# Narrower first and last batch tiles: several steps packed per PSUM slot, product groups of varying size, and plan, gather pacing and semaphore counts reworked to match

A Trainium2 kernel in raw Bass, reviewed for correctness before it was run.

## The reference

~~~python
import numpy as np
import jax
import jax.numpy as jnp
def _softmax(x, axis=-1):
    return jax.nn.softmax(x, axis=axis)
def _gelu(x):
    return jax.nn.gelu(x, approximate=True)
def _silu(x):
    return jax.nn.silu(x)
def _sigmoid(x):
    return jax.nn.sigmoid(x)
def _layernorm(x, axis=-1, eps=1e-05):
    m = jnp.mean(x, axis=axis, keepdims=True)
    v = jnp.var(x, axis=axis, keepdims=True)
    return (x - m) / jnp.sqrt(v + eps)
def _scatter_add(tgt, idx, src, axis=0):
    return tgt.at[idx].add(src)
def _segment_sum(src, seg, n):
    return jax.ops.segment_sum(src, seg, n)
kernel_name = 'mk_dlrm_tower_d1_rec_r8_a5f555'
def setup_inputs(seed: int=0):
    np.random.seed(seed)
    _w = jnp.asarray
    def _rec_inputs():
        import jax
        import jax.numpy as jnp
        _tk = jax.random.key(seed)
        dense_ctx = jax.random.normal(jax.random.fold_in(_tk, 190), (2048, 16), jnp.float32)
        ids = jnp.stack([jax.random.randint(jax.random.fold_in(_tk, 200 + f), (2048,), 0, v, jnp.int32) for f, v in enumerate([1000, 125000, 1250, 12500, 12500, 1250, 1000, 1000, 12500, 12500, 125000, 12500, 125000, 12500, 1250, 1000, 1250, 1250, 12500, 1000, 12500, 1000, 1000, 1000, 1000, 1000, 1250, 1250, 1000, 1000, 1000, 1000])], axis=1)
        tbl_0 = 0.05 * jax.random.normal(jax.random.fold_in(_tk, 500 + 0), (1000, 64), jnp.float32)
        tbl_1 = 0.05 * jax.random.normal(jax.random.fold_in(_tk, 500 + 1), (125000, 64), jnp.float32)
        tbl_2 = 0.05 * jax.random.normal(jax.random.fold_in(_tk, 500 + 2), (1250, 64), jnp.float32)
        tbl_3 = 0.05 * jax.random.normal(jax.random.fold_in(_tk, 500 + 3), (12500, 64), jnp.float32)
        tbl_4 = 0.05 * jax.random.normal(jax.random.fold_in(_tk, 500 + 4), (12500, 64), jnp.float32)
        tbl_5 = 0.05 * jax.random.normal(jax.random.fold_in(_tk, 500 + 5), (1250, 64), jnp.float32)
        tbl_6 = 0.05 * jax.random.normal(jax.random.fold_in(_tk, 500 + 6), (1000, 64), jnp.float32)
        tbl_7 = 0.05 * jax.random.normal(jax.random.fold_in(_tk, 500 + 7), (1000, 64), jnp.float32)
        tbl_8 = 0.05 * jax.random.normal(jax.random.fold_in(_tk, 500 + 8), (12500, 64), jnp.float32)
        tbl_9 = 0.05 * jax.random.normal(jax.random.fold_in(_tk, 500 + 9), (12500, 64), jnp.float32)
        tbl_10 = 0.05 * jax.random.normal(jax.random.fold_in(_tk, 500 + 10), (125000, 64), jnp.float32)
        tbl_11 = 0.05 * jax.random.normal(jax.random.fold_in(_tk, 500 + 11), (12500, 64), jnp.float32)
        tbl_12 = 0.05 * jax.random.normal(jax.random.fold_in(_tk, 500 + 12), (125000, 64), jnp.float32)
        tbl_13 = 0.05 * jax.random.normal(jax.random.fold_in(_tk, 500 + 13), (12500, 64), jnp.float32)
        tbl_14 = 0.05 * jax.random.normal(jax.random.fold_in(_tk, 500 + 14), (1250, 64), jnp.float32)
        tbl_15 = 0.05 * jax.random.normal(jax.random.fold_in(_tk, 500 + 15), (1000, 64), jnp.float32)
        tbl_16 = 0.05 * jax.random.normal(jax.random.fold_in(_tk, 500 + 16), (1250, 64), jnp.float32)
        tbl_17 = 0.05 * jax.random.normal(jax.random.fold_in(_tk, 500 + 17), (1250, 64), jnp.float32)
        tbl_18 = 0.05 * jax.random.normal(jax.random.fold_in(_tk, 500 + 18), (12500, 64), jnp.float32)
        tbl_19 = 0.05 * jax.random.normal(jax.random.fold_in(_tk, 500 + 19), (1000, 64), jnp.float32)
        tbl_20 = 0.05 * jax.random.normal(jax.random.fold_in(_tk, 500 + 20), (12500, 64), jnp.float32)
        tbl_21 = 0.05 * jax.random.normal(jax.random.fold_in(_tk, 500 + 21), (1000, 64), jnp.float32)
        tbl_22 = 0.05 * jax.random.normal(jax.random.fold_in(_tk, 500 + 22), (1000, 64), jnp.float32)
        tbl_23 = 0.05 * jax.random.normal(jax.random.fold_in(_tk, 500 + 23), (1000, 64), jnp.float32)
        tbl_24 = 0.05 * jax.random.normal(jax.random.fold_in(_tk, 500 + 24), (1000, 64), jnp.float32)
        tbl_25 = 0.05 * jax.random.normal(jax.random.fold_in(_tk, 500 + 25), (1000, 64), jnp.float32)
        tbl_26 = 0.05 * jax.random.normal(jax.random.fold_in(_tk, 500 + 26), (1250, 64), jnp.float32)
        tbl_27 = 0.05 * jax.random.normal(jax.random.fold_in(_tk, 500 + 27), (1250, 64), jnp.float32)
        tbl_28 = 0.05 * jax.random.normal(jax.random.fold_in(_tk, 500 + 28), (1000, 64), jnp.float32)
        tbl_29 = 0.05 * jax.random.normal(jax.random.fold_in(_tk, 500 + 29), (1000, 64), jnp.float32)
        tbl_30 = 0.05 * jax.random.normal(jax.random.fold_in(_tk, 500 + 30), (1000, 64), jnp.float32)
        tbl_31 = 0.05 * jax.random.normal(jax.random.fold_in(_tk, 500 + 31), (1000, 64), jnp.float32)
        _rk = jax.random.fold_in(_tk, 7)
        W_top1 = 0.0428746 * jax.random.normal(jax.random.fold_in(_tk, 801), (544, 512), jnp.float32)
        W_top2 = 0.0441942 * jax.random.normal(jax.random.fold_in(_tk, 802), (512, 256), jnp.float32)
        W_top3 = 0.0625 * jax.random.normal(jax.random.fold_in(_tk, 803), (256, 1), jnp.float32)
        b_top1 = jnp.zeros((512,), jnp.float32)
        b_top2 = jnp.zeros((256,), jnp.float32)
        return (dense_ctx, ids, tbl_0, tbl_1, tbl_2, tbl_3, tbl_4, tbl_5, tbl_6, tbl_7, tbl_8, tbl_9, tbl_10, tbl_11, tbl_12, tbl_13, tbl_14, tbl_15, tbl_16, tbl_17, tbl_18, tbl_19, tbl_20, tbl_21, tbl_22, tbl_23, tbl_24, tbl_25, tbl_26, tbl_27, tbl_28, tbl_29, tbl_30, tbl_31, W_top1, b_top1, W_top2, b_top2, W_top3)
    dense_ctx, ids, tbl_0, tbl_1, tbl_2, tbl_3, tbl_4, tbl_5, tbl_6, tbl_7, tbl_8, tbl_9, tbl_10, tbl_11, tbl_12, tbl_13, tbl_14, tbl_15, tbl_16, tbl_17, tbl_18, tbl_19, tbl_20, tbl_21, tbl_22, tbl_23, tbl_24, tbl_25, tbl_26, tbl_27, tbl_28, tbl_29, tbl_30, tbl_31, W_top1, b_top1, W_top2, b_top2, W_top3 = _rec_inputs()
    def _L0_rec_setup():
        import jax, jax.numpy as jnp
        import numpy as np
        B, F, D = (512, 32, 64)
        II, JJ = np.triu_indices(F, k=1)
        P = II.shape[0]
        key = jax.random.key(seed)
        kx, kk = jax.random.split(key)
        x = jax.random.normal(kx, (B, F, D), dtype=jnp.float32)
        kernels = jax.random.normal(kk, (P, D, D), dtype=jnp.float32) * 0.001
        return {'x': x, 'kernels': kernels}
    _L0_rec_all = _L0_rec_setup()
    _L0_rec_in = {k: v for k, v in _L0_rec_all.items() if k in ('kernels',)}
    del _L0_rec_all
    return {'dense_ctx': dense_ctx, 'ids': ids, 'tbl_0': tbl_0, 'tbl_1': tbl_1, 'tbl_2': tbl_2, 'tbl_3': tbl_3, 'tbl_4': tbl_4, 'tbl_5': tbl_5, 'tbl_6': tbl_6, 'tbl_7': tbl_7, 'tbl_8': tbl_8, 'tbl_9': tbl_9, 'tbl_10': tbl_10, 'tbl_11': tbl_11, 'tbl_12': tbl_12, 'tbl_13': tbl_13, 'tbl_14': tbl_14, 'tbl_15': tbl_15, 'tbl_16': tbl_16, 'tbl_17': tbl_17, 'tbl_18': tbl_18, 'tbl_19': tbl_19, 'tbl_20': tbl_20, 'tbl_21': tbl_21, 'tbl_22': tbl_22, 'tbl_23': tbl_23, 'tbl_24': tbl_24, 'tbl_25': tbl_25, 'tbl_26': tbl_26, 'tbl_27': tbl_27, 'tbl_28': tbl_28, 'tbl_29': tbl_29, 'tbl_30': tbl_30, 'tbl_31': tbl_31, 'W_top1': W_top1, 'b_top1': b_top1, 'W_top2': W_top2, 'b_top2': b_top2, 'W_top3': W_top3, 'L0_rec_kernels': _L0_rec_in['kernels']}
def reference(dense_ctx, ids, tbl_0, tbl_1, tbl_2, tbl_3, tbl_4, tbl_5, tbl_6, tbl_7, tbl_8, tbl_9, tbl_10, tbl_11, tbl_12, tbl_13, tbl_14, tbl_15, tbl_16, tbl_17, tbl_18, tbl_19, tbl_20, tbl_21, tbl_22, tbl_23, tbl_24, tbl_25, tbl_26, tbl_27, tbl_28, tbl_29, tbl_30, tbl_31, W_top1, b_top1, W_top2, b_top2, W_top3, L0_rec_kernels):
    import jax
    import jax.numpy as jnp
    def _L0_rec_ref(x, kernels):
        import jax, jax.numpy as jnp
        import numpy as np
        B, F, D = (512, 32, 64)
        II, JJ = np.triu_indices(F, k=1)
        P = II.shape[0]
        z = jnp.sum(x, axis=-1)
        xi = x[:, II, :]
        xj = x[:, JJ, :]
        outer = jnp.einsum('bpd,pde,bpe->bp', xi, kernels, xj)
        return jnp.concatenate([z, outer], axis=1)
    e = jnp.stack([tbl_0[ids[:, 0]], tbl_1[ids[:, 1]], tbl_2[ids[:, 2]], tbl_3[ids[:, 3]], tbl_4[ids[:, 4]], tbl_5[ids[:, 5]], tbl_6[ids[:, 6]], tbl_7[ids[:, 7]], tbl_8[ids[:, 8]], tbl_9[ids[:, 9]], tbl_10[ids[:, 10]], tbl_11[ids[:, 11]], tbl_12[ids[:, 12]], tbl_13[ids[:, 13]], tbl_14[ids[:, 14]], tbl_15[ids[:, 15]], tbl_16[ids[:, 16]], tbl_17[ids[:, 17]], tbl_18[ids[:, 18]], tbl_19[ids[:, 19]], tbl_20[ids[:, 20]], tbl_21[ids[:, 21]], tbl_22[ids[:, 22]], tbl_23[ids[:, 23]], tbl_24[ids[:, 24]], tbl_25[ids[:, 25]], tbl_26[ids[:, 26]], tbl_27[ids[:, 27]], tbl_28[ids[:, 28]], tbl_29[ids[:, 29]], tbl_30[ids[:, 30]], tbl_31[ids[:, 31]]], axis=1)
    z = _L0_rec_ref(e, L0_rec_kernels)
    z = z.reshape(z.shape[0], -1)
    h = jnp.concatenate([z, dense_ctx], axis=1)
    h = jnp.maximum(h @ W_top1 + b_top1, 0.0)
    h = jnp.maximum(h @ W_top2 + b_top2, 0.0)
    y = h @ W_top3
    return y
_drawn_inputs = setup_inputs
def setup_inputs(seed=0):
    import zlib
    import numpy as np
    out = dict(_drawn_inputs(seed))
    spreads = {'b_top1': (0.0, 0.1), 'b_top2': (0.0, 0.1)}
    factors = {'L0_rec_kernels': 64.0}
    for name, (base, spread) in spreads.items():
        noise = np.random.default_rng([zlib.crc32(name.encode()), seed]).standard_normal(out[name].shape)
        drawn = base * np.exp(spread * noise) if base else spread * noise
        out[name] = jnp.asarray(drawn.astype(out[name].dtype))
    for name, factor in factors.items():
        out[name] = (out[name] * factor).astype(out[name].dtype)
    return out
~~~

## The kernel before

This version passed the check below.

~~~python
import concourse.bass as bass
from concourse import mybir
from contextlib import ExitStack
P = 128
BATCH, FIELDS, DIM = 2048, 32, 64
DENSE = 16
N1, N2 = 512, 256
COUPLES = FIELDS // 2
TILE = 512
WIDTHS = [256, 256, 512, 512, 512]
TILES = len(WIDTHS)
GATHER_SLOTS = 8
XT_SLOTS = 20
FIRST_EXTRA = XT_SLOTS
EXTRAS = 4
Y_SLOTS = 3
GROUP = 4
PROD_SLOTS = 2 * GROUP
SETS = COUPLES // 4
QUADRANTS = 4
STRIPS = 16
J1, J2 = N1 // P, N2 // P
K_CHUNKS = [2, 4, 8, 8, 8, 8, 8, 8, 8, 8, 8, 8, 8, 8, 8, 8, 6]
def steps_of_tile():
    steps = []
    for k in range(COUPLES):
        if k == COUPLES - 1:
            steps += [("inner", SETS - 1, n) for n in range(3)]
        steps += [("pair", k, m) for m in range(k - k % 2)]
        if k % 4 == 0 and k:
            steps += [("inner", k // 4 - 1, n) for n in range(3)]
    return steps
def inner_units(s, n):
    a, b, c, d, e, f, g, h = range(8 * s, 8 * s + 8)
    return [((a, (c, d)), (h, (e, f))),
            ((c, (b, d)), (f, (e, g))),
            ((g, (e, h)), (b, (a, d)))][n]
def units_of(step):
    kind, k, m = step
    if kind == "pair":
        return (2 * k, (2 * m, 2 * m + 1)), (2 * k + 1, (2 * m, 2 * m + 1))
    return inner_units(k, m)
STEPS = steps_of_tile()
N_STEPS = len(STEPS)
N_GROUPS = N_STEPS // GROUP
UNITS = 2 * N_STEPS
CHUNKS = -(-N_STEPS // (2 * STRIPS))
GROUPS_PER_CHUNK = 2 * STRIPS // GROUP
PAIRS = FIELDS * (FIELDS - 1) // 2
assert sum(WIDTHS) == BATCH and N_STEPS % GROUP == 0 and 4 * UNITS // 2 >= PAIRS and sum(K_CHUNKS) == N_STEPS
def step_at(*step):
    return STEPS.index(step)
def k_chunk(d):
    c = 0
    while d >= sum(K_CHUNKS[:c + 1]):
        c += 1
    return c
def chunk_of(g):
    return g // GROUPS_PER_CHUNK
def ends_chunk(g):
    return g == N_GROUPS - 1 or chunk_of(g + 1) > chunk_of(g)
def unit_place(u):
    r = u % (QUADRANTS * STRIPS)
    return r % QUADRANTS, r // QUADRANTS
def last_step_of_couple(k):
    out = 0
    for d, (kind, a, b) in enumerate(STEPS):
        if kind == "pair" and k in (a, b) or kind == "inner" and a == k // 4:
            out = d
    return out
def first_step_of_couple(k):
    return min(d for d, (kind, a, _) in enumerate(STEPS) if kind == "pair" and a >= k)
def rowsets(t):
    return WIDTHS[t] // P
def first_block(t):
    return sum(WIDTHS[:t]) // P
AHEAD = 6
PAIR_STEPS = [8, 20, 36, 56, 72, 84, 100, 116]
MLP_STEPS = (4, 12, 20, 28)
def first_tile_work():
    work = {d: [] for d in range(N_STEPS)}
    for k in range(COUPLES):
        d = first_step_of_couple(k)
        work[d if k <= 8 else d - 3 if k < COUPLES - 1 else step_at("inner", SETS - 1, 0) - 9].append(("couple", 0, k))
    for s, d in enumerate((first_step_of_couple(4), step_at("inner", 1, 0) - 6, step_at("inner", 2, 0) - 8,
                           step_at("inner", SETS - 1, 0) - 7)):
        work[d].append(("extra", 0, s))
    for j in range(0, AHEAD, 2):
        work[N_STEPS - GROUP * (AHEAD - j) // 2].append(("couples", 1, j))
    work[N_STEPS - GROUP * (AHEAD // 2 + 1)].append(("fields", 0, 0))
    return work
def later_tile_work(t):
    work = {d: [] for d in range(N_STEPS)}
    for j, d in enumerate(PAIR_STEPS):
        n = COUPLES * t + AHEAD + 2 * j
        if n < COUPLES * TILES:
            work[d].append(("couples", *divmod(n, COUPLES)))
        if AHEAD + 2 * j == COUPLES - 2:
            work[d + GROUP].append(("fields", t, 0))
    for d, what in zip(MLP_STEPS, (("mlp1", t - 1, 0), ("mlp1", t - 1, 1), ("mlp2", t - 1, 0), ("mlp3", t - 1, 0))):
        work[d].append(what)
    work[2].append(("extra", t, 0))
    for s in range(1, SETS):
        work[step_at("inner", s - 1, 2) + 10].append(("extra", t, s))
    return work
def plan(t):
    work = first_tile_work() if t == 0 else later_tile_work(t)
    order = []
    for d in range(N_STEPS):
        order += work[d]
        order.append(("step", t, d))
        if d % GROUP == GROUP - 1:
            g = d // GROUP
            if g > 0:
                order.append(("sum", t, g - 1))
            elif t > 0:
                order.append(("sum", t - 1, N_GROUPS - 1))
    if t == TILES - 1:
        order.append(("sum", t, N_GROUPS - 1))
        order += [("mlp1", t, 0), ("mlp1", t, 1), ("mlp2", t, 0), ("mlp3", t, 0)]
    return order
PLAN = [what for t in range(TILES) for what in plan(t)]
Y_ORDER = [what for what in PLAN if what[0] not in ("sum", "extra")]
Y_USES = {what: u for u, what in enumerate(Y_ORDER)}
def y_use(*what):
    return Y_USES[what]
def copy_use(t, k):
    for what in (("couple", t, k), ("couples", t, k), ("couples", t, k - 1)):
        if what in Y_USES:
            return Y_USES[what]
def act_uses_through(u):
    return sum(what[0] != "step" for what in Y_ORDER[:u + 1])
def copied(t, k):
    return act_uses_through(copy_use(t, k))
GATHER_LEAD = 48
STEPS_BEFORE = {}
_steps = 0
for _what in PLAN:
    STEPS_BEFORE[_what] = _steps
    _steps += _what[0] == "step"
def steps_before_gather(t, k, i):
    what = Y_ORDER[copy_use(t, k)]
    count = 2 * rowsets(t)
    return STEPS_BEFORE[what] - GATHER_LEAD + (i + count * (k - what[2])) * 2 * TILE // P // count
def slot_of(t, k):
    return (COUPLES * t + k) % XT_SLOTS
def slots_of(t, step):
    kind, k, m = step
    if kind == "pair":
        return slot_of(t, m), slot_of(t, m)
    return [(slot_of(t, 4 * k + 1), slot_of(t, 4 * k + 2)),
            (FIRST_EXTRA, FIRST_EXTRA + 2), (FIRST_EXTRA + 1, FIRST_EXTRA + 3)][m]
def tower_program(nc, dense, ids, tables, pair_k, w1, w1z, b1, w2, b2, w3, out):
    f32, i32 = mybir.dt.float32, mybir.dt.int32
    ACT = mybir.ActivationFunctionType
    ALU = mybir.AluOpType
    with ExitStack() as ctx:
        def sb(name, shape, dt=f32):
            return ctx.enter_context(nc.sbuf_tensor(name, shape, dt))
        def bank(name, shape):
            return ctx.enter_context(nc.psum_tensor(name, shape, f32))
        def sem(name):
            return ctx.enter_context(nc.semaphore(name))
        kw = sb("kw", [P, N_STEPS, P])
        xt = sb("xt", [P, XT_SLOTS + EXTRAS, TILE])
        prod = sb("prod", [P, PROD_SLOTS, 2, TILE])
        rows = sb("rows", [P, GATHER_SLOTS, TILE // P, 2, DIM])
        h_in = sb("h_in", [P, CHUNKS, TILE])
        z_rows = sb("z_rows", [P, TILE // P, 2, DIM])
        z_in = sb("z_in", [P, TILE])
        h1 = sb("h1", [P, J1, TILE])
        h2 = sb("h2", [P, J2, TILE])
        w1_sb = sb("w1_sb", [P, CHUNKS, N1])
        w1z_sb = sb("w1z_sb", [P, N1])
        w2_sb = sb("w2_sb", [P, J1, N2])
        w3_sb = sb("w3_sb", [P, J2])
        b1_sb = sb("b1_sb", [P, J1])
        b2_sb = sb("b2_sb", [P, J2])
        ids_sb = sb("ids_sb", [P, BATCH // P, FIELDS], i32)
        ident = sb("ident", [P, P])
        spare = sb("spare", [P, 2 * P])
        ones_strip = sb("ones_strip", [P, 62])
        y_banks = [bank(f"y{i}", [P, 2, TILE]) for i in range(Y_SLOTS)]
        accs = [bank(f"acc{i}", [P, TILE]) for i in range(2)]
        ids_loaded = sem("ids_loaded")
        ident_zeroed = sem("ident_zeroed")
        strip_zeroed = sem("strip_zeroed")
        consts_made = sem("consts_made")
        z_rows_zeroed = sem("z_rows_zeroed")
        k_loaded = [sem(f"k_loaded{c}") for c in range(len(K_CHUNKS))]
        gathered = [sem(f"gathered{s}") for s in range(GATHER_SLOTS)]
        extra_made = sem("extra_made")
        y_full = sem("y_full")
        y_read = sem("y_read")
        act_read = sem("act_read")
        summed = sem("summed")
        acc_read = sem("acc_read")
        paused = sem("paused")
        fields_summed = sem("fields_summed")
        fields_doubled = sem("fields_doubled")
        dense_loaded = sem("dense_loaded")
        small_loaded = sem("small_loaded")
        weights_loaded = sem("weights_loaded")
        out_stored = sem("out_stored")
        block = ctx.enter_context(nc.Block())
        def couple(t, k):
            return COUPLES * t + k
        def rows_in(n):
            return sum(16 * 2 * rowsets(m // COUPLES) for m in range(n % GATHER_SLOTS, n + 1, GATHER_SLOTS))
        @block.gpsimd
        def _(pool):
            pool.memset(ident[:], 0.0).then_inc(ident_zeroed, 1)
            pool.wait_ge(ident_zeroed, 1)
            pool.affine_select(out=ident[:], in_=ident[:], compare_op=ALU.not_equal, fill=1.0, base=0,
                               pattern=[[-1, P]], channel_multiplier=1).then_inc(consts_made, 1)
            pool.wait_ge(ids_loaded, 16)
            for t in range(TILES):
                for k in range(COUPLES):
                    n = couple(t, k)
                    s = n % GATHER_SLOTS
                    if n >= GATHER_SLOTS:
                        pool.wait_ge(y_full, copy_use(*divmod(n - GATHER_SLOTS, COUPLES)) + 1)
                        pool.wait_ge(fields_summed, n - GATHER_SLOTS + 1)
                    for h in range(2):
                        for c in range(rowsets(t)):
                            f = 2 * k + h
                            b = first_block(t) + c
                            if t > 0:
                                pool.wait_ge(y_read, steps_before_gather(t, k, rowsets(t) * h + c))
                            else:
                                pauses = 2 * rowsets(t) * k + rowsets(t) * h + c
                                if pauses > 0:
                                    pool.wait_ge(paused, pauses)
                                pool.memset(spare[:], 0.0).then_inc(paused, 1)
                            pool.indirect_dma_start(
                                out=rows[:, s, c, h, :], out_offset=None, in_=tables[f],
                                in_offset=bass.IndirectOffsetOnAxis(ap=ids_sb[:, b, f:f + 1], axis=0)
                            ).then_inc(gathered[s], 16)
            for s in range(GATHER_SLOTS):
                pool.wait_ge(gathered[s], rows_in(COUPLES * TILES - GATHER_SLOTS + s))
        @block.sync
        def _(sp):
            sp.dma_start(ids_sb[:], ids).then_inc(ids_loaded, 16)
            first = 0
            for c, n in enumerate(K_CHUNKS):
                sp.dma_start(kw[:, first:first + n, :],
                             pair_k[:, first * P:(first + n) * P].rearrange("p (k e) -> p k e", e=P)
                             ).then_inc(k_loaded[c], 16)
                first += n
            sp.dma_start(b1_sb[:], b1).then_inc(small_loaded, 16)
            sp.dma_start(b2_sb[:], b2).then_inc(small_loaded, 16)
            sp.dma_start(w3_sb[:], w3).then_inc(small_loaded, 16)
            sp.dma_start(w1_sb[:], w1).then_inc(weights_loaded, 16)
            sp.dma_start(w1z_sb[:], w1z).then_inc(weights_loaded, 16)
            sp.dma_start(w2_sb[:], w2).then_inc(weights_loaded, 16)
            sp.wait_ge(z_rows_zeroed, 1)
            for t in range(TILES):
                if t > 0:
                    sp.wait_ge(y_full, y_use("fields", t - 1, 0) + 1)
                for half in range(2):
                    sp.dma_start(z_rows[:, 0:rowsets(t), half, FIELDS:FIELDS + DENSE],
                                 dense[:, first_block(t):first_block(t) + rowsets(t), :]).then_inc(dense_loaded, 16)
        @block.scalar
        def _(act):
            def copy_couples(t, k, count):
                u = copy_use(t, k)
                w = WIDTHS[t]
                act.wait_ge(y_full, u + 1)
                if couple(t, k) >= XT_SLOTS:
                    before, kb = divmod(couple(t, k) + count - 1 - XT_SLOTS, COUPLES)
                    act.wait_ge(y_read, N_STEPS * before + last_step_of_couple(kb) + 1)
                s = slot_of(t, k)
                nc.scalar.copy(xt[:, s:s + count, 0:w], y_banks[u % Y_SLOTS][:, 0:count, 0:w]).then_inc(act_read, 1)
            def make_extra(t, s):
                b, d, e = [slot_of(t, 4 * s + n) for n in range(3)]
                g = slot_of(t, 4 * s + 3)
                act.wait_ge(act_read, copied(t, 4 * s + 3))
                if s > 0:
                    act.wait_ge(y_read, N_STEPS * t + step_at("inner", s - 1, 2) + 1)
                elif t > 0:
                    act.wait_ge(y_read, N_STEPS * (t - 1) + step_at("inner", SETS - 1, 2) + 1)
                x0, x1, x2, x3 = range(FIRST_EXTRA, FIRST_EXTRA + EXTRAS)
                w = WIDTHS[t]
                nc.scalar.copy(xt[0:DIM, x0, 0:w], xt[DIM:P, b, 0:w]).then_inc(extra_made, 1)
                nc.scalar.copy(xt[0:DIM, x3, 0:w], xt[0:DIM, b, 0:w]).then_inc(extra_made, 1)
                nc.scalar.copy(xt[DIM:P, x0:x3 + 1:3, 0:w], xt[DIM:P, d:d + 1, 0:w].to_broadcast([DIM, 2, w])
                               ).then_inc(extra_made, 1)
                nc.scalar.copy(xt[0:DIM, x1:x2 + 1, 0:w], xt[0:DIM, e:e + 1, 0:w].to_broadcast([DIM, 2, w])
                               ).then_inc(extra_made, 1)
                nc.scalar.copy(xt[DIM:P, x2, 0:w], xt[0:DIM, g, 0:w]).then_inc(extra_made, 1)
                nc.scalar.copy(xt[DIM:P, x1, 0:w], xt[DIM:P, g, 0:w]).then_inc(extra_made, 1)
            def read_acc(t, c):
                act.wait_ge(summed, N_GROUPS * t + min(GROUPS_PER_CHUNK * (c + 1), N_GROUPS))
                if t > 0:
                    act.wait_ge(y_full, y_use("mlp1", t - 1, 1) + 1)
                w = WIDTHS[t]
                nc.scalar.copy(h_in[:, c, 0:w], accs[(CHUNKS * t + c) % 2][:, 0:w]).then_inc(acc_read, 1)
            def read_fields(t):
                u = y_use("fields", t, 0)
                w = WIDTHS[t]
                act.wait_ge(y_full, u + 1)
                nc.scalar.copy(z_in[:, 0:w], y_banks[u % Y_SLOTS][:, 0, 0:w]).then_inc(act_read, 1)
            def read_mlp1(t, pair):
                u = y_use("mlp1", t, pair)
                w = WIDTHS[t]
                if t == 0 and pair == 0:
                    act.wait_ge(small_loaded, 48)
                elif pair == 0:
                    act.wait_ge(y_full, y_use("mlp2", t - 1, 0) + 1)
                    act.wait_ge(out_stored, 16 * t)
                act.wait_ge(y_full, u + 1)
                for h in range(2):
                    j = 2 * pair + h
                    last = nc.scalar.activation(h1[:, j, 0:w], y_banks[u % Y_SLOTS][:, h, 0:w], ACT.Relu,
                                                bias=b1_sb[:, j:j + 1])
                last.then_inc(act_read, 1)
            def read_mlp2(t):
                u = y_use("mlp2", t, 0)
                w = WIDTHS[t]
                if t > 0:
                    act.wait_ge(y_full, y_use("mlp3", t - 1, 0) + 1)
                act.wait_ge(y_full, u + 1)
                for j in range(J2):
                    last = nc.scalar.activation(h2[:, j, 0:w], y_banks[u % Y_SLOTS][:, j, 0:w], ACT.Relu,
                                                bias=b2_sb[:, j:j + 1])
                last.then_inc(act_read, 1)
            def read_mlp3(t):
                u = y_use("mlp3", t, 0)
                w = WIDTHS[t]
                act.wait_ge(y_full, u + 1)
                nc.scalar.copy(h1[0:1, 0, 0:w], y_banks[u % Y_SLOTS][0:1, 0, 0:w]).then_inc(act_read, 1)
                act.wait_ge(act_read, act_uses_through(u))
                act.dma_start(out[0:1, P * first_block(t):P * first_block(t) + w], h1[0:1, 0, 0:w]
                              ).then_inc(out_stored, 16)
            for what, t, n in PLAN:
                if what == "couple":
                    copy_couples(t, n, 1)
                elif what == "couples":
                    copy_couples(t, n, 2)
                elif what == "extra":
                    make_extra(t, n)
                elif what == "sum" and ends_chunk(n):
                    read_acc(t, chunk_of(n))
                elif what == "fields":
                    read_fields(t)
                elif what == "mlp1":
                    read_mlp1(t, n)
                elif what == "mlp2":
                    read_mlp2(t)
                elif what == "mlp3":
                    read_mlp3(t)
            act.wait_ge(out_stored, 16 * TILES)
        @block.vector
        def _(dve):
            dve.memset(ones_strip[:], 0.0).then_inc(strip_zeroed, 1)
            dve.memset(z_rows[:], 0.0).then_inc(z_rows_zeroed, 1)
            dve.wait_ge(strip_zeroed, 1)
            dve.memset(ones_strip[0:DIM, 30:31], 1.0).then_inc(consts_made, 1)
            dve.memset(ones_strip[DIM:P, 31:32], 1.0).then_inc(consts_made, 1)
            dve.wait_ge(z_rows_zeroed, 1)
            def field_sums(t, k):
                n = couple(t, k)
                dve.wait_ge(gathered[n % GATHER_SLOTS], rows_in(n))
                if k == 0 and t > 0:
                    dve.wait_ge(y_full, y_use("fields", t - 1, 0) + 1)
                nc.vector.reduce_sum(z_rows[:, 0:rowsets(t), 0, 2 * k:2 * k + 2],
                                     rows[:, n % GATHER_SLOTS, 0:rowsets(t), :, :], axis=mybir.AxisListType.X
                                     ).then_inc(fields_summed, 1)
                if k == COUPLES - 1:
                    dve.wait_ge(fields_summed, n + 1)
                    nc.vector.tensor_copy(z_rows[:, 0:rowsets(t), 1, 0:FIELDS], z_rows[:, 0:rowsets(t), 0, 0:FIELDS]
                                          ).then_inc(fields_doubled, 1)
            def multiply(t, d):
                n = N_STEPS * t + d
                g = N_GROUPS * t + d // GROUP
                u = y_use("step", t, d)
                w = WIDTHS[t]
                dve.wait_ge(y_full, u + 1)
                if g >= 2 and d % GROUP == 0:
                    dve.wait_ge(summed, g - 1)
                if STEPS[d][0] == "inner" and STEPS[d][2] > 0:
                    dve.wait_ge(extra_made, 6 * (SETS * t + STEPS[d][1] + 1))
                m0, m1 = slots_of(t, STEPS[d])
                if m0 == m1:
                    x = xt[:, m0:m0 + 1, 0:w].to_broadcast([P, 2, w])
                elif m0 < m1:
                    x = xt[:, m0:m1 + 1:m1 - m0, 0:w]
                nc.vector.tensor_tensor(prod[:, n % PROD_SLOTS, :, 0:w], y_banks[u % Y_SLOTS][:, :, 0:w], x, ALU.mult
                                        ).then_inc(y_read, 1)
            for what, t, n in PLAN:
                if what == "couple":
                    field_sums(t, n)
                elif what == "couples":
                    field_sums(t, n)
                    field_sums(t, n + 1)
                elif what == "step":
                    multiply(t, n)
        @block.tensor
        def _(pe):
            def take_y(u):
                if u >= Y_SLOTS:
                    kind, t, d = Y_ORDER[u - Y_SLOTS]
                    if kind == "step":
                        pe.wait_ge(y_read, N_STEPS * t + d + 1)
                    else:
                        pe.wait_ge(act_read, act_uses_through(u - Y_SLOTS))
                return y_banks[u % Y_SLOTS]
            def transpose_couples(t, k, count):
                y = None
                for h in range(count):
                    n = couple(t, k + h)
                    s = n % GATHER_SLOTS
                    pe.wait_ge(gathered[s], rows_in(n))
                    if h == 0:
                        y = take_y(copy_use(t, k))
                    for c in range(rowsets(t)):
                        last = nc.tensor.transpose(y[:, h, P * c:P * c + P],
                                                   rows[:, s, c, :, :].rearrange("p h d -> p (h d)"), ident[:])
                last.then_inc(y_full, 1)
            def do_step(t, d):
                units = units_of(STEPS[d])
                pe.wait_ge(act_read, copied(t, max(units[0][0], units[1][0]) // 2))
                if t == 0 and (d == 0 or k_chunk(d) != k_chunk(d - 1)):
                    pe.wait_ge(k_loaded[k_chunk(d)], 16)
                y = take_y(y_use("step", t, d))
                w = WIDTHS[t]
                for h in range(2):
                    part = slice(DIM * h, DIM * h + DIM)
                    last = nc.tensor.matmul(y[:, h, 0:w], kw[part, d, :], xt[part, slot_of(t, units[h][0] // 2), 0:w],
                                            start=True, stop=True)
                last.then_inc(y_full, 1)
            def sum_group(t, g):
                c = CHUNKS * t + chunk_of(g)
                acc = accs[c % 2]
                w = WIDTHS[t]
                if (g == 0 or chunk_of(g - 1) != chunk_of(g)) and c >= 2:
                    pe.wait_ge(acc_read, c - 1)
                pe.wait_ge(y_read, N_STEPS * t + GROUP * (g + 1))
                for i in range(2 * GROUP):
                    u = 2 * GROUP * g + i
                    q, s = unit_place(u)
                    last = nc.tensor.matmul(acc[32 * q:32 * q + 32, 0:w], ones_strip[:, 30 - 2 * s:62 - 2 * s],
                                            prod[:, (N_STEPS * t + u // 2) % PROD_SLOTS, u % 2, 0:w],
                                            start=s == 0, stop=ends_chunk(g) and i >= 2 * GROUP - QUADRANTS)
                last.then_inc(summed, 1)
            def transpose_fields(t):
                pe.wait_ge(fields_doubled, t + 1)
                pe.wait_ge(dense_loaded, 32 * (t + 1))
                y = take_y(y_use("fields", t, 0))
                for c in range(rowsets(t)):
                    last = nc.tensor.transpose(y[:, 0, P * c:P * c + P],
                                               z_rows[:, c, :, :].rearrange("p h d -> p (h d)"), ident[:])
                last.then_inc(y_full, 1)
            def mlp1(t, pair):
                if pair == 0:
                    if t == 0:
                        pe.wait_ge(weights_loaded, 48)
                    pe.wait_ge(acc_read, CHUNKS * (t + 1))
                    pe.wait_ge(act_read, act_uses_through(y_use("fields", t, 0)))
                w = WIDTHS[t]
                y = take_y(y_use("mlp1", t, pair))
                for h in range(2):
                    j = 2 * pair + h
                    for c in range(CHUNKS):
                        nc.tensor.matmul(y[:, h, 0:w], w1_sb[:, c, j * P:(j + 1) * P], h_in[:, c, 0:w],
                                         start=c == 0, stop=False)
                for h in range(2):
                    part = slice(DIM * h, DIM * h + DIM)
                    j = 2 * pair + h
                    last = nc.tensor.matmul(y[:, h, 0:w], w1z_sb[part, j * P:(j + 1) * P], z_in[part, 0:w],
                                            start=False, stop=True)
                last.then_inc(y_full, 1)
            def mlp2(t):
                pe.wait_ge(act_read, act_uses_through(y_use("mlp1", t, 1)))
                y = take_y(y_use("mlp2", t, 0))
                w = WIDTHS[t]
                for j in range(J2):
                    for c in range(J1):
                        last = nc.tensor.matmul(y[:, j, 0:w], w2_sb[:, c, j * P:(j + 1) * P], h1[:, c, 0:w],
                                                start=c == 0, stop=c == J1 - 1)
                last.then_inc(y_full, 1)
            def mlp3(t):
                pe.wait_ge(act_read, act_uses_through(y_use("mlp2", t, 0)))
                y = take_y(y_use("mlp3", t, 0))
                w = WIDTHS[t]
                for c in range(J2):
                    last = nc.tensor.matmul(y[0:1, 0, 0:w], w3_sb[:, c:c + 1], h2[:, c, 0:w],
                                            start=c == 0, stop=c == J2 - 1)
                last.then_inc(y_full, 1)
            pe.wait_ge(consts_made, 3)
            for what, t, n in PLAN:
                if what == "couple":
                    transpose_couples(t, n, 1)
                elif what == "couples":
                    transpose_couples(t, n, 2)
                elif what == "step":
                    do_step(t, n)
                elif what == "sum":
                    sum_group(t, n)
                elif what == "fields":
                    transpose_fields(t)
                elif what == "mlp1":
                    mlp1(t, n)
                elif what == "mlp2":
                    mlp2(t)
                elif what == "mlp3":
                    mlp3(t)
def kernel(**inputs):
    import numpy as np
    import concourse.bacc as bacc
    from concourse.bass_utils import run_bass_kernel_spmd
    f32 = mybir.dt.float32
    nc = bacc.Bacc("TRN2", target_bir_lowering=False, num_devices=1)
    arrays = {}
    def dram_in(name, a):
        a = np.ascontiguousarray(a)
        arrays[name] = a
        return nc.dram_tensor(name, a.shape, mybir.dt.from_np(a.dtype), kind="ExternalInput").ap()
    ids = np.asarray(inputs["ids"]).reshape(BATCH // P, P, FIELDS).transpose(1, 0, 2)
    dense = np.asarray(inputs["dense_ctx"]).reshape(BATCH // P, P, DENSE).transpose(1, 0, 2)
    index = {}
    for i in range(FIELDS):
        for j in range(i + 1, FIELDS):
            index[(i, j)] = len(index)
    pair_k = np.asarray(inputs["L0_rec_kernels"])
    w_top1 = np.asarray(inputs["W_top1"])
    k = np.zeros((P, N_STEPS, P), pair_k.dtype)
    w1 = np.zeros((CHUNKS, P, N1), w_top1.dtype)
    for d, step in enumerate(STEPS):
        for h, (i, targets) in enumerate(units_of(step)):
            u = 2 * d + h
            q, s = unit_place(u)
            for n, f in enumerate(targets):
                pair = index[(min(i, f), max(i, f))]
                k[DIM * h:DIM * h + DIM, d, DIM * n:DIM * n + DIM] = pair_k[pair] if i < f else pair_k[pair].T
                w1[u // (QUADRANTS * STRIPS), 32 * q + 2 * s + n] = w_top1[FIELDS + pair]
    w1z = np.zeros((P, N1), w_top1.dtype)
    for half in (0, DIM):
        w1z[half:half + FIELDS] = w_top1[:FIELDS]
        w1z[half + FIELDS:half + FIELDS + DENSE] = w_top1[FIELDS + PAIRS:]
    args = [
        dram_in("dense", dense),
        dram_in("ids", ids),
        [dram_in(f"tbl_{f}", np.asarray(inputs[f"tbl_{f}"])) for f in range(FIELDS)],
        dram_in("pair_k", k.reshape(P, N_STEPS * P)),
        dram_in("w1", w1.transpose(1, 0, 2)),
        dram_in("w1z", w1z),
        dram_in("b1", np.asarray(inputs["b_top1"]).reshape(J1, P).T),
        dram_in("w2", np.asarray(inputs["W_top2"]).reshape(J1, P, N2).transpose(1, 0, 2)),
        dram_in("b2", np.asarray(inputs["b_top2"]).reshape(J2, P).T),
        dram_in("w3", np.asarray(inputs["W_top3"]).reshape(J2, P).T),
        nc.dram_tensor("out", (1, BATCH), f32, kind="ExternalOutput").ap(),
    ]
    tower_program(nc, *args)
    r = run_bass_kernel_spmd(nc, [arrays], core_ids=[0])
    return r.results[0]["out"].reshape(BATCH, 1)
~~~

## The change

The batch is cut into six tiles, `WIDTHS = [128, 256, 512, 512, 512, 128]`, so that the pipeline fills and drains on narrow tiles. To keep PSUM slots and product slots full on a narrow tile, `pack(t)` steps share one Y slot and one product slot, and a summing group spans `GROUP_SLOTS * pack(t)` steps. Plan entries are rounded to pack boundaries. Gather pacing is counted in full-width step equivalents, and every semaphore count is recomputed from the new grouping.

~~~diff
--- before.py
+++ after.py
@@ -6,17 +6,17 @@
 DENSE = 16
 N1, N2 = 512, 256
 COUPLES = FIELDS // 2
 TILE = 512
-WIDTHS = [256, 256, 512, 512, 512]
+WIDTHS = [128, 256, 512, 512, 512, 128]
 TILES = len(WIDTHS)
 GATHER_SLOTS = 8
 XT_SLOTS = 20
 FIRST_EXTRA = XT_SLOTS
 EXTRAS = 4
 Y_SLOTS = 3
-GROUP = 4
-PROD_SLOTS = 2 * GROUP
+GROUP_SLOTS = 4
+PROD_SLOTS = 2 * GROUP_SLOTS
 SETS = COUPLES // 4
 QUADRANTS = 4
 STRIPS = 16
 J1, J2 = N1 // P, N2 // P
@@ -41,25 +41,32 @@
         return (2 * k, (2 * m, 2 * m + 1)), (2 * k + 1, (2 * m, 2 * m + 1))
     return inner_units(k, m)
 STEPS = steps_of_tile()
 N_STEPS = len(STEPS)
-N_GROUPS = N_STEPS // GROUP
 UNITS = 2 * N_STEPS
 CHUNKS = -(-N_STEPS // (2 * STRIPS))
-GROUPS_PER_CHUNK = 2 * STRIPS // GROUP
+CHUNK_STEPS = 2 * STRIPS
 PAIRS = FIELDS * (FIELDS - 1) // 2
-assert sum(WIDTHS) == BATCH and N_STEPS % GROUP == 0 and 4 * UNITS // 2 >= PAIRS and sum(K_CHUNKS) == N_STEPS
+assert sum(WIDTHS) == BATCH and 4 * UNITS // 2 >= PAIRS and sum(K_CHUNKS) == N_STEPS
 def step_at(*step):
     return STEPS.index(step)
 def k_chunk(d):
     c = 0
     while d >= sum(K_CHUNKS[:c + 1]):
         c += 1
     return c
-def chunk_of(g):
-    return g // GROUPS_PER_CHUNK
-def ends_chunk(g):
-    return g == N_GROUPS - 1 or chunk_of(g + 1) > chunk_of(g)
+def pack(t):
+    return TILE // WIDTHS[t]
+def groups(t):
+    size = GROUP_SLOTS * pack(t)
+    return list(range(0, N_STEPS, size)) + [N_STEPS]
+def group_number(t, d):
+    return sum(len(groups(before)) - 1 for before in range(t)) + d // (GROUP_SLOTS * pack(t))
+def ends_chunk(t, g):
+    end = groups(t)[g + 1]
+    return end == N_STEPS or end % CHUNK_STEPS == 0
+assert all(P % pack(t) == 0 and N_STEPS % pack(t) == 0 and CHUNK_STEPS % (GROUP_SLOTS * pack(t)) == 0
+           for t in range(TILES))
 def unit_place(u):
     r = u % (QUADRANTS * STRIPS)
     return r % QUADRANTS, r // QUADRANTS
 def last_step_of_couple(k):
@@ -75,56 +82,60 @@
 def first_block(t):
     return sum(WIDTHS[:t]) // P
 AHEAD = 6
 PAIR_STEPS = [8, 20, 36, 56, 72, 84, 100, 116]
-MLP_STEPS = (4, 12, 20, 28)
+PAUSED_TILES = 1
+MLP_STEPS = (0, 8, 16, 24)
 def first_tile_work():
     work = {d: [] for d in range(N_STEPS)}
+    p = pack(0)
     for k in range(COUPLES):
         d = first_step_of_couple(k)
-        work[d if k <= 8 else d - 3 if k < COUPLES - 1 else step_at("inner", SETS - 1, 0) - 9].append(("couple", 0, k))
+        d = d if k <= 8 else d - 3 if k < COUPLES - 1 else step_at("inner", SETS - 1, 0) - 9
+        work[d // p * p].append(("couple", 0, k))
     for s, d in enumerate((first_step_of_couple(4), step_at("inner", 1, 0) - 6, step_at("inner", 2, 0) - 8,
                            step_at("inner", SETS - 1, 0) - 7)):
-        work[d].append(("extra", 0, s))
+        work[d // p * p].append(("extra", 0, s))
     for j in range(0, AHEAD, 2):
-        work[N_STEPS - GROUP * (AHEAD - j) // 2].append(("couples", 1, j))
-    work[N_STEPS - GROUP * (AHEAD // 2 + 1)].append(("fields", 0, 0))
+        work[N_STEPS - 2 * (AHEAD - j)].append(("couples", 1, j))
+    work[N_STEPS - 2 * AHEAD - 4].append(("fields", 0, 0))
     return work
 def later_tile_work(t):
     work = {d: [] for d in range(N_STEPS)}
+    p = pack(t)
     for j, d in enumerate(PAIR_STEPS):
         n = COUPLES * t + AHEAD + 2 * j
         if n < COUPLES * TILES:
-            work[d].append(("couples", *divmod(n, COUPLES)))
+            work[d // p * p].append(("couples", *divmod(n, COUPLES)))
         if AHEAD + 2 * j == COUPLES - 2:
-            work[d + GROUP].append(("fields", t, 0))
+            work[d // p * p + 4].append(("fields", t, 0))
     for d, what in zip(MLP_STEPS, (("mlp1", t - 1, 0), ("mlp1", t - 1, 1), ("mlp2", t - 1, 0), ("mlp3", t - 1, 0))):
-        work[d].append(what)
-    work[2].append(("extra", t, 0))
+        work[groups(t)[1] + d].append(what)
+    work[0].append(("extra", t, 0))
     for s in range(1, SETS):
-        work[step_at("inner", s - 1, 2) + 10].append(("extra", t, s))
+        work[(step_at("inner", s - 1, 2) + 10) // p * p].append(("extra", t, s))
     return work
 def plan(t):
     work = first_tile_work() if t == 0 else later_tile_work(t)
     order = []
     for d in range(N_STEPS):
         order += work[d]
         order.append(("step", t, d))
-        if d % GROUP == GROUP - 1:
-            g = d // GROUP
+        if d + 1 in groups(t):
+            g = groups(t).index(d + 1) - 1
             if g > 0:
                 order.append(("sum", t, g - 1))
             elif t > 0:
-                order.append(("sum", t - 1, N_GROUPS - 1))
+                order.append(("sum", t - 1, len(groups(t - 1)) - 2))
     if t == TILES - 1:
-        order.append(("sum", t, N_GROUPS - 1))
+        order.append(("sum", t, len(groups(t)) - 2))
         order += [("mlp1", t, 0), ("mlp1", t, 1), ("mlp2", t, 0), ("mlp3", t, 0)]
     return order
 PLAN = [what for t in range(TILES) for what in plan(t)]
-Y_ORDER = [what for what in PLAN if what[0] not in ("sum", "extra")]
+Y_ORDER = [what for what in PLAN if what[0] not in ("sum", "extra") and (what[0] != "step" or what[2] % pack(what[1]) == 0)]
 Y_USES = {what: u for u, what in enumerate(Y_ORDER)}
-def y_use(*what):
-    return Y_USES[what]
+def y_use(kind, t, n):
+    return Y_USES[(kind, t, n // pack(t) * pack(t) if kind == "step" else n)]
 def copy_use(t, k):
     for what in (("couple", t, k), ("couples", t, k), ("couples", t, k - 1)):
         if what in Y_USES:
             return Y_USES[what]
@@ -137,12 +148,16 @@
 _steps = 0
 for _what in PLAN:
     STEPS_BEFORE[_what] = _steps
     _steps += _what[0] == "step"
+FULL_STEPS = [0]
+for _t in range(TILES):
+    for _d in range(N_STEPS):
+        FULL_STEPS.append(FULL_STEPS[-1] + WIDTHS[_t] / TILE)
 def steps_before_gather(t, k, i):
     what = Y_ORDER[copy_use(t, k)]
-    count = 2 * rowsets(t)
-    return STEPS_BEFORE[what] - GATHER_LEAD + (i + count * (k - what[2])) * 2 * TILE // P // count
+    goal = FULL_STEPS[STEPS_BEFORE[what]] - GATHER_LEAD + i + 2 * rowsets(t) * (k - what[2])
+    return sum(done <= goal for done in FULL_STEPS) - 1 if goal > 0 else 0
 def slot_of(t, k):
     return (COUPLES * t + k) % XT_SLOTS
 def slots_of(t, step):
     kind, k, m = step
@@ -162,9 +177,9 @@
         def sem(name):
             return ctx.enter_context(nc.semaphore(name))
         kw = sb("kw", [P, N_STEPS, P])
         xt = sb("xt", [P, XT_SLOTS + EXTRAS, TILE])
-        prod = sb("prod", [P, PROD_SLOTS, 2, TILE])
+        prod = sb("prod", [P, PROD_SLOTS, 2 * TILE])
         rows = sb("rows", [P, GATHER_SLOTS, TILE // P, 2, DIM])
         h_in = sb("h_in", [P, CHUNKS, TILE])
         z_rows = sb("z_rows", [P, TILE // P, 2, DIM])
         z_in = sb("z_in", [P, TILE])
@@ -202,8 +217,16 @@
         small_loaded = sem("small_loaded")
         weights_loaded = sem("weights_loaded")
         out_stored = sem("out_stored")
         block = ctx.enter_context(nc.Block())
+        def y_part(t, d):
+            u, w, i = y_use("step", t, d), WIDTHS[t], d % pack(t)
+            return y_banks[u % Y_SLOTS][:, :, i * w:i * w + w]
+        def prod_part(t, d):
+            w, i = WIDTHS[t], d % (GROUP_SLOTS * pack(t))
+            slot = GROUP_SLOTS * (group_number(t, d) % 2) + i // pack(t)
+            first = i % pack(t) * 2 * w
+            return prod[:, slot, first:first + 2 * w].rearrange("p (h b) -> p h b", h=2)
         def couple(t, k):
             return COUPLES * t + k
         def rows_in(n):
             return sum(16 * 2 * rowsets(m // COUPLES) for m in range(n % GATHER_SLOTS, n + 1, GATHER_SLOTS))
@@ -224,11 +247,12 @@
                     for h in range(2):
                         for c in range(rowsets(t)):
                             f = 2 * k + h
                             b = first_block(t) + c
-                            if t > 0:
-                                pool.wait_ge(y_read, steps_before_gather(t, k, rowsets(t) * h + c))
-                            else:
+                            steps = steps_before_gather(t, k, rowsets(t) * h + c) if t > 0 else 0
+                            if steps > 0:
+                                pool.wait_ge(y_read, steps)
+                            elif t < PAUSED_TILES:
                                 pauses = 2 * rowsets(t) * k + rowsets(t) * h + c
                                 if pauses > 0:
                                     pool.wait_ge(paused, pauses)
                                 pool.memset(spare[:], 0.0).then_inc(paused, 1)
@@ -289,9 +313,9 @@
                                ).then_inc(extra_made, 1)
                 nc.scalar.copy(xt[DIM:P, x2, 0:w], xt[0:DIM, g, 0:w]).then_inc(extra_made, 1)
                 nc.scalar.copy(xt[DIM:P, x1, 0:w], xt[DIM:P, g, 0:w]).then_inc(extra_made, 1)
             def read_acc(t, c):
-                act.wait_ge(summed, N_GROUPS * t + min(GROUPS_PER_CHUNK * (c + 1), N_GROUPS))
+                act.wait_ge(summed, group_number(t, min(CHUNK_STEPS * (c + 1), N_STEPS) - 1) + 1)
                 if t > 0:
                     act.wait_ge(y_full, y_use("mlp1", t - 1, 1) + 1)
                 w = WIDTHS[t]
                 nc.scalar.copy(h_in[:, c, 0:w], accs[(CHUNKS * t + c) % 2][:, 0:w]).then_inc(acc_read, 1)
@@ -338,10 +362,10 @@
                 elif what == "couples":
                     copy_couples(t, n, 2)
                 elif what == "extra":
                     make_extra(t, n)
-                elif what == "sum" and ends_chunk(n):
-                    read_acc(t, chunk_of(n))
+                elif what == "sum" and ends_chunk(t, n):
+                    read_acc(t, groups(t)[n] // CHUNK_STEPS)
                 elif what == "fields":
                     read_fields(t)
                 elif what == "mlp1":
                     read_mlp1(t, n)
@@ -370,24 +394,22 @@
                     dve.wait_ge(fields_summed, n + 1)
                     nc.vector.tensor_copy(z_rows[:, 0:rowsets(t), 1, 0:FIELDS], z_rows[:, 0:rowsets(t), 0, 0:FIELDS]
                                           ).then_inc(fields_doubled, 1)
             def multiply(t, d):
-                n = N_STEPS * t + d
-                g = N_GROUPS * t + d // GROUP
-                u = y_use("step", t, d)
-                w = WIDTHS[t]
-                dve.wait_ge(y_full, u + 1)
-                if g >= 2 and d % GROUP == 0:
+                g = group_number(t, d)
+                w = WIDTHS[t]
+                if d % pack(t) == 0:
+                    dve.wait_ge(y_full, y_use("step", t, d) + 1)
+                if g >= 2 and d in groups(t):
                     dve.wait_ge(summed, g - 1)
                 if STEPS[d][0] == "inner" and STEPS[d][2] > 0:
                     dve.wait_ge(extra_made, 6 * (SETS * t + STEPS[d][1] + 1))
                 m0, m1 = slots_of(t, STEPS[d])
                 if m0 == m1:
                     x = xt[:, m0:m0 + 1, 0:w].to_broadcast([P, 2, w])
                 elif m0 < m1:
                     x = xt[:, m0:m1 + 1:m1 - m0, 0:w]
-                nc.vector.tensor_tensor(prod[:, n % PROD_SLOTS, :, 0:w], y_banks[u % Y_SLOTS][:, :, 0:w], x, ALU.mult
-                                        ).then_inc(y_read, 1)
+                nc.vector.tensor_tensor(prod_part(t, d), y_part(t, d), x, ALU.mult).then_inc(y_read, 1)
             for what, t, n in PLAN:
                 if what == "couple":
                     field_sums(t, n)
                 elif what == "couples":
@@ -400,9 +422,9 @@
             def take_y(u):
                 if u >= Y_SLOTS:
                     kind, t, d = Y_ORDER[u - Y_SLOTS]
                     if kind == "step":
-                        pe.wait_ge(y_read, N_STEPS * t + d + 1)
+                        pe.wait_ge(y_read, N_STEPS * t + d + pack(t))
                     else:
                         pe.wait_ge(act_read, act_uses_through(u - Y_SLOTS))
                 return y_banks[u % Y_SLOTS]
             def transpose_couples(t, k, count):
@@ -421,28 +443,31 @@
                 units = units_of(STEPS[d])
                 pe.wait_ge(act_read, copied(t, max(units[0][0], units[1][0]) // 2))
                 if t == 0 and (d == 0 or k_chunk(d) != k_chunk(d - 1)):
                     pe.wait_ge(k_loaded[k_chunk(d)], 16)
-                y = take_y(y_use("step", t, d))
+                if d % pack(t) == 0:
+                    take_y(y_use("step", t, d))
+                y = y_part(t, d)
                 w = WIDTHS[t]
                 for h in range(2):
                     part = slice(DIM * h, DIM * h + DIM)
-                    last = nc.tensor.matmul(y[:, h, 0:w], kw[part, d, :], xt[part, slot_of(t, units[h][0] // 2), 0:w],
+                    last = nc.tensor.matmul(y[:, h, :], kw[part, d, :], xt[part, slot_of(t, units[h][0] // 2), 0:w],
                                             start=True, stop=True)
-                last.then_inc(y_full, 1)
+                if d % pack(t) == pack(t) - 1:
+                    last.then_inc(y_full, 1)
             def sum_group(t, g):
-                c = CHUNKS * t + chunk_of(g)
+                first, end = groups(t)[g:g + 2]
+                c = CHUNKS * t + first // CHUNK_STEPS
                 acc = accs[c % 2]
                 w = WIDTHS[t]
-                if (g == 0 or chunk_of(g - 1) != chunk_of(g)) and c >= 2:
+                if first % CHUNK_STEPS == 0 and c >= 2:
                     pe.wait_ge(acc_read, c - 1)
-                pe.wait_ge(y_read, N_STEPS * t + GROUP * (g + 1))
-                for i in range(2 * GROUP):
-                    u = 2 * GROUP * g + i
+                pe.wait_ge(y_read, N_STEPS * t + end)
+                for u in range(2 * first, 2 * end):
                     q, s = unit_place(u)
                     last = nc.tensor.matmul(acc[32 * q:32 * q + 32, 0:w], ones_strip[:, 30 - 2 * s:62 - 2 * s],
-                                            prod[:, (N_STEPS * t + u // 2) % PROD_SLOTS, u % 2, 0:w],
-                                            start=s == 0, stop=ends_chunk(g) and i >= 2 * GROUP - QUADRANTS)
+                                            prod_part(t, u // 2)[:, u % 2, :],
+                                            start=s == 0, stop=ends_chunk(t, g) and u >= 2 * end - QUADRANTS)
                 last.then_inc(summed, 1)
             def transpose_fields(t):
                 pe.wait_ge(fields_doubled, t + 1)
                 pe.wait_ge(dense_loaded, 32 * (t + 1))
~~~

## The check

The check is the build for the chip, then a run in the instruction-level simulator with its race detector on. The run must end, and the outputs must be finite and agree with the reference within bounds. The ways it can end:

A. it passes
B. a data race: two accesses to the same memory (SBUF, PSUM or DRAM) that nothing orders, a PSUM bank conflict among them
C. a semaphore race: a wait that different increments can meet, or an increment or clear that is not ordered with a wait and can change what the wait sees
D. deadlock or hang: instructions wait on each other for ever, whether the build finds the cycle, the simulator stops, or the run times out
E. NaN or inf turns up in an output or on the way
F. wrong values: finite, but they differ from the reference by more than the check allows
G. a read of memory that was never written or still holds another tile's data, or an access out of bounds
H. the build refuses the kernel: no space, an operand or instruction that the hardware rules do not allow, or a check of the builder such as low-precision accumulation
I. the chip stops the program with an error

## The review, before the run

Constants first. `N_STEPS` is 112 pair steps plus 12 inner steps, 124 in all. `CHUNKS` is 4 and `pack` is 4, 2, 1, 1, 1, 4. `groups(t)` gives 8, 16, 31, 31, 31 and 8 groups, the last one short in tiles 0, 1 and 5. 124 divides by 4, and chunk edges at multiples of 32 are always group edges.

**`y_full` order against `Y_ORDER` (least trusted place).** A pack takes its number at its first step, but PE increments only when `d % pack(t) == pack(t) - 1`. Any transpose or MLP use planned inside a pack would increment before that pack, so `y_full` would reach the value awaited for the pack while it is unfinished.
- Tile 0 couples round down to 0, 0, 0, 0, 4, 8, 12, 20, 24, 32, 40, 52, 60, 76, 88, 96.
- `("couples", 1, j)` falls at 112, 116, 120 and `fields` at 108.
- Later tiles use `PAIR_STEPS`, all multiples of 4, and `fields` at 76.
- MLP work starts at `groups(t)[1]`: 8, 16, 24, 32 in tile 1 and 16, 24, 32, 40 in tile 5.

Nothing falls inside a pack, so the counts agree.

**Y slots.** `take_y` waits for `N_STEPS * t + d + pack(t)`, using the older use's own `t`, so all its multiplies are done. DVE waits for `y_full` at the pack's first step, and that increment comes after the last matmul. PE and DVE are therefore never in the same bank together.

Each matmul has `start=True, stop=True` on disjoint columns. A later start clears written bits, not data, and nothing accumulates there. The Trainium skill's "PSUM — Partial Sum Buffer" allows this, and the old transposes already packed a bank this way. Half h always uses the same row tile and bank.

**Couples ready before use.** Rounding only moves copies earlier. Step 11 needs couple 5 (copied at 8), step 27 needs 8 (at 24), step 81 needs 13 (at 76). In tile 5, pack 44 needs couple 10 (at 36) and pack 92 needs couple 14 (at 72).

**A copy waiting on its own pack.** `("couples", 1, 4)` waits for `y_read` 112 and is planned at 120. `("couples", 2, 4)` waits for 124+112 and is planned at 116 of tile 1. No copy waits for a step of an unfinished pack.

**Extras.** In tile 5 they sit at 0, 20, 44 and 88. They need local `y_read` 11, 38 and 81 for sets 1 to 3, and the previous tile's 110 for set 0. All lie in finished packs, before inner steps 9, 36, 79 and 108.

**Product slots.** The half is `group_number(t, d) % 2`. Group g waits for `summed >= g-1`, so group g-2 has been read, across tile edges too. PE issues sum g-2 at the end of group g-1, before the steps of g. `first + 2*w` never exceeds 1024, so the part stays in its slot.

**Accumulators.** `first % CHUNK_STEPS == 0` guards each chunk with `acc_read >= c-1`. `read_acc` waits for the right number of groups; in tile 0, chunk 0 waits for 2. The last four units of a chunk cover each quadrant once for `stop`. `h_in` reuse waits for `mlp1(t-1, 1)`, at step 24 of tile 5, while `read_acc(5, 0)` comes after step 47.

**Gathers.** The goal is at least 33 full steps before the copy, so the returned index precedes the copy in the plan and closes no cycle. Quarters and halves are exact in floating point. A zero result in tile 1 skips the pacing wait, but the `y_full` and `fields_summed` guards on `rows` remain. `rows_in` follows the mixed widths, and 96 couples divide by 8 for the final waits.

**Fields and output.** `z_rows` refill still waits for the previous field transpose. Output offsets are blocks 0, 1, 3, 7, 11, 15.

**Build.** No reference to `GROUP`, `N_GROUPS` or `chunk_of` remains. Buffer sizes are unchanged. The split `"p (h b) -> p h b"` has known sizes, and `slots_of` never gives `m0 > m1`, because set slots start at multiples of 4. Unit dimensions from `rowsets` of 1 are new but ordinary.

**Numerics.** Products and accumulation order are the same.

Chances: A 0.90, B 0.03, C 0.01, D 0.02, E 0.005, F 0.01, G 0.01, H 0.01, I 0.005.

Forecast: A

## The result

The version passed the check.

## An earlier try

An earlier version of this change deadlocked:

~~~text
DeadlockException: Deadlock detected!
simulate(): machine quiescent with 14 timeline(s) still parked — deadlock:
  core 0 I-2314: parked on SemWait { wait: SyncWait { sync_type: semaphore, id: 131, ant_name: Some("y_full"), wait_mode: sem_ge_imm, wait_value: Some(99), wait_reg: None }, receive_overhead_ns: 0 }
  core 0 I-2415: parked on SemWait { wait: SyncWait { sync_type: semaphore, id: 131, ant_name: Some("y_full"), wait_mode: sem_ge_imm, wait_value: Some(54), wait_reg: None }, receive_overhead_ns: 8 }
  core 0 I-2416: parked on DeviceAcquire { device: Engine { engine: Activation, component: WAIT_STAGE }, role: OTHER, parts: DeviceParts { mask: 65535, mode: 0 } }
  core 0 I-2418: parked on DeviceAcquire { device: Engine { engine: Activation, component: WAIT_STAGE }, role: OTHER, parts: DeviceParts { mask: 65535, mode: 0 } }
  core 0 I-2420: parked on DeviceAcquire { device: Engine { engine: Activation, component: WAIT_STAGE }, role: OTHER, parts: DeviceParts { mask: 65535, mode: 0 } }
  core 0 I-3075: parked on SemWait { wait: SyncWait { sync_type: semaphore, id: 131, ant_name: Some("y_full"), wait_mode: sem_ge_imm, wait_value: Some(55), wait_reg: None }, receive_overhead_ns: 7 }
[cut]
~~~

From that version to this one:

~~~diff
--- before.py
+++ after.py
@@ -84,7 +84,7 @@
 AHEAD = 6
 PAIR_STEPS = [8, 20, 36, 56, 72, 84, 100, 116]
 PAUSED_TILES = 1
-MLP_STEPS = (4, 12, 20, 28)
+MLP_STEPS = (0, 8, 16, 24)
 def first_tile_work():
     work = {d: [] for d in range(N_STEPS)}
     p = pack(0)
@@ -109,7 +109,7 @@
         if AHEAD + 2 * j == COUPLES - 2:
             work[d // p * p + 4].append(("fields", t, 0))
     for d, what in zip(MLP_STEPS, (("mlp1", t - 1, 0), ("mlp1", t - 1, 1), ("mlp2", t - 1, 0), ("mlp3", t - 1, 0))):
-        work[d].append(what)
+        work[groups(t)[1] + d].append(what)
     work[0].append(("extra", t, 0))
     for s in range(1, SETS):
         work[(step_at("inner", s - 1, 2) + 10) // p * p].append(("extra", t, s))
~~~

## Why

**MLP placement (decided by the earlier try).** `mlp1(t-1, 0)` on PE waits at `pe.wait_ge(acc_read, CHUNKS * (t + 1))`, that is, for every chunk of its tile to have been read. The last chunk is read only after the last group's sum. `plan` emits that sum when the next tile's first group closes.

In the earlier version the code order in tile 1 was steps 0 to 3, `("mlp1", 0, 0)`, steps 4 to 7, `("sum", 0, 7)`. PE, the waiter, needs `acc_read` to reach 4. The fourth increment comes from `read_acc(0, 3)` on ScalarE, which waits for `summed` to reach 8. PE itself must issue that eighth sum, and it stands after the wait. On ScalarE, `read_mlp1(0, 0)` also stands before `read_acc(0, 3)`.

The counts match the tool message. Tile 0 has 16 couple uses, 31 packs, 3 `couples` and 1 `fields`, making 51. Tile 1's packs at steps 0 and 2 are uses 51 and 52, `mlp1` is 53, and the pack at step 4 is 54. ScalarE then waits for `y_full` 54 and VectorE for 55, and both values are printed. PE's own entry does not appear in the part shown.

`work[groups(t)[1] + d].append(what)` with `MLP_STEPS = (0, 8, 16, 24)` puts `mlp1(t-1, 0)` at step 8 in tile 1, 16 in tile 5 and 4 in the full-width tiles. Each follows the sum. The old fixed step 4 was safe because a group was four steps, so the sum came right after step 3.

**`y_full` numbering.** A pack is numbered at its first step and incremented after its last matmul. All other Y uses sit on pack boundaries through `d // p * p` or multiples of 4. Had a couple stayed at an unrounded step inside a pack, its transpose would have raised `y_full` to the value VectorE awaits for the unfinished pack (not run).

**Y slot reuse.** `pe.wait_ge(y_read, N_STEPS * t + d + pack(t))` covers every multiply of the old pack. Leaving `d + 1` would have let PE write a bank that VectorE still reads (not run).

**Starts within one bank.** Packed steps each use `start=True` on disjoint columns. The Trainium skill's "PSUM — Partial Sum Buffer" says a start clears written-bits, not data. Nothing is added to a finished column.

**Product halves.** `GROUP_SLOTS * (group_number(t, d) % 2)` alternates by group, so short last groups of 12 or 4 steps do not shift the halves. `dve.wait_ge(summed, g - 1)` holds group g until group g-2 has been summed. PE issues that sum at the end of group g-1, before any step of g.

**Accumulators.** `first % CHUNK_STEPS == 0` finds chunk starts, and an assert makes chunk edges group edges. `read_acc` waits for `group_number(...) + 1` sums. `read_acc(t, 0)` also waits for `mlp1(t - 1, 1)`, which is planned earlier: step 16 against 39 in tile 1, and step 24 against 47 in tile 5.

**What is not settled.** The pass shows that the whole set of orders and counts holds in one run. It does not test each guard alone, and it gives no time, so any gain from the narrow tiles is not shown.

## On a chip

The simulator pass gives no measured time and does not show how the gather pacing behaves on hardware. By the Trainium skill's "PSUM — Partial Sum Buffer", accesses by two engines to one bank and quadrant at the same time raise an error on the chip. In the code, `y_full` and `y_read` are raised by the matmuls and multiplies themselves, and the waits on them order the step accesses of PE and VectorE to the Y banks, but no chip run is shown.

## The review in hindsight

The forecast was right. The step that decided most was comparing `y_full` increments at a pack's end with numbers given at its first step, and listing every plan position to show that none falls inside a pack.

There is one real gap. "MLP work starts at `groups(t)[1]`: 8, 16, 24, 32 in tile 1 and 16, 24, 32, 40 in tile 5" was tested there only for pack alignment. The earlier positions 4, 12, 20, 28 are also multiples of 4, so the same test would have accepted the version that deadlocked.

The missing step was `pe.wait_ge(acc_read, CHUNKS * (t + 1))` traced back through `read_acc` to `("sum", t - 1, len(groups(t - 1)) - 2)`, which PE issues when the first group closes. The review traced the opposite direction only, with `h_in` reuse waiting for `mlp1(t-1, 1)`.

## What to carry to other kernels

When a group size becomes variable, look for constants that were safe only because of the old size. Here a fixed step 4 meant "after the last sum of the tile before".
For each wait on an in-order engine, follow the increment back through the other engines, and check that the instruction of the same engine it finally rests on comes earlier in that engine's order.
Alignment of positions is a separate test and does not show this.
